# A change to a kernel

A Trainium2 kernel in Tile. Each change is traced through the code before it is run; then its result is given, and at the end why.

## The inputs

From the reference program:

~~~python
kernel_name = 'mk_xattn_ffn_d2_seqx_r8_7acc7f'
~~~

The reference program's inputs, by name, type and shape:

~~~text
x: float32 [8, 256, 128]
ctx_1024: float32 [8, 256, 128]
mask_Bx16xS2_ik1: int32 [8, 16, 256]
L0_xattn_Wq: float32 [128, 128]
L0_xattn_bq: float32 [128]
L0_xattn_Wk: float32 [128, 128]
L0_xattn_bk: float32 [128]
L0_xattn_Wv: float32 [128, 128]
L0_xattn_bv: float32 [128]
L0_ffn_W_router: float32 [128, 8]
L0_ffn_b_router: float32 [8]
L0_ffn_W1: float32 [8, 128, 512]
L0_ffn_b1: float32 [8, 512]
L0_ffn_W2: float32 [8, 512, 128]
L0_ffn_b2: float32 [8, 128]
L1_xattn_w_q: float32 [1024, 128]
L1_xattn_w_k: float32 [1024, 128]
L1_xattn_w_v: float32 [1024, 128]
L1_xattn_w_o: float32 [128, 1024]
L1_ffn_W_gate: float32 [128, 8]
L1_ffn_Wg: float32 [8, 128, 352]
L1_ffn_Wu: float32 [8, 128, 352]
L1_ffn_Wd: float32 [8, 352, 128]
~~~

## The kernel

This version passes the check below. Parts that the changes do not touch are left out, as marked.

~~~python
import math
from contextlib import ExitStack
import concourse.bass as bass
import concourse.tile as tile
from concourse import mybir
from concourse.bass import ts
from concourse.masks import make_identity
from concourse._compat import with_exitstack
F32 = mybir.dt.float32
I32 = mybir.dt.int32
BF16 = mybir.dt.bfloat16
AF = mybir.ActivationFunctionType
ALU = mybir.AluOpType
AX = mybir.AxisListType
P = 128
B = 8
S = 256
QT = S // P
D = 128
H = 16
DK0 = 8
DK1 = 64
E = 8
FF0 = 512
FF1 = 352
G = 512
GT = G // P
NG = B * S // G
T = B * S
NT = T // P
NJ = (2 * T + E * (P - 1)) // P
ROW = D + 1
XT = T + P
NX = E * XT + E * P
NEG = -1.0e9
HUGE = 1.0e30
HH = H // 2
NS = QT * HH
LAG = 14
NC = H * DK1 // P
NU = NC // 2
NPART = 3
R_MASK = NPART * NPART * DK0
R_MAX = R_MASK + 2
R_ALL = R_MAX + NPART
VP = 32
EPS = 1e-5
CH0 = [(c * P, P) for c in range(FF0 // P)]
# ... lines 49 to 78 left out
):
    nc = tc.nc
    cst = ctx.enter_context(tc.tile_pool(name="cst", bufs=1))
    kv = ctx.enter_context(tc.tile_pool(name="kv", bufs=2))
    wk = ctx.enter_context(tc.tile_pool(name="wk", bufs=2))
    sm = ctx.enter_context(tc.tile_pool(name="sm", bufs=2))
    dp = ctx.enter_context(tc.tile_pool(name="dp", bufs=3, space=bass.MemoryType.DRAM))
    dr = ctx.enter_context(tc.tile_pool(name="dr", bufs=1, space=bass.MemoryType.DRAM))
    ps = ctx.enter_context(tc.tile_pool(name="ps", bufs=2, space=bass.MemoryType.PSUM))
    ET = mybir.EngineType
    ctx.enter_context(tc.manual_schedule(engines={ET.PE, ET.Activation, ET.DVE, ET.SP}))
    def bank(tag, name, dt=F32):
        return ps.tile([P, 512 * 4 // mybir.dt.size(dt)], dt, tag=tag, name=name, bufs=1 if tag in ("pv", "y") else 2)
    writes = {}
    def after(dma, key):
        for w in writes.get(key, ()):
            tc.add_manual_dep(
                dma.ins, w.ins.name,
                mybir.DependencyInfo(mybir.DependencyClass.Sync, mybir.DependencyReason.DATA),
                reason="rows by index",
            )
        return dma
    def free(key, dma):
        tc.declare_no_dep(dma.ins, group=key, reason="disjoint rows")
        tc.add_to_no_dep_group(key, dma.ins)
        writes.setdefault(key, []).append(dma)
    side = []
    def tick():
        for g in list(side):
            if next(g, side) is side:
                side.remove(g)
    def drain():
        while side:
            tick()
    def load(shape, src, name, dt=F32, pool=cst, tag=None, bufs=None, eng=nc.sync):
        t = pool.tile(shape, dt, tag=tag or name, name=name, bufs=bufs)
        eng.dma_start(out=t, in_=src)
        return t
    xt = [cst.tile([P, D], F32, tag=f"x{i}", name=f"x{i}") for i in range(NT)]
    ct = [cst.tile([P, S], F32, tag=f"c{b}", name=f"c{b}") for b in range(B)]
    def load_x(i):
        nc.sync.dma_start(out=xt[i], in_=x[ts(i, P), :])
    def load_c(b):
        nc.sync.dma_start(out=ct[b], in_=ctxT[:, ts(b, S)])
    brow = cst.tile([1, 2, D], F32, tag="brow", name="brow")
    with nc.allow_non_contiguous_dma(reason="two rows of biases, once"):
        for i, src in enumerate((bq0, bk0)):
            nc.scalar.dma_start(
                out=brow[:, i, :].rearrange("o (d g j) -> o d g j", d=DK0, g=4),
                in_=src.rearrange("(o j z) g -> o z g j", o=1, z=32)[:, :DK0],
            )
    load_x(0)
    load_x(1)
    wq0_pad = load([P, 4, P], wq0, "wq0p", pool=wk, tag="g2", bufs=5)
    load_c(0)
    wk0_pad = load([P, 4, P], wk0, "wk0p", pool=wk, tag="g2", bufs=5)
    load_x(2)
    load_x(3)
    load_c(1)
    mask_sb = load([P, S], hash_k.rearrange("b (h s) -> (b h) s", s=S), "mask", dt=I32, pool=wk, tag="ns", bufs=4)
    wv0_sb = load([P, D], wv0, "wv0")
    bv0_sb = load([P, D], bv0.to_broadcast([P, D]), "bv0")
    wr0_sb = cst.tile([P, E], F32, tag="wr0", name="wr0")
    br0_sb = cst.tile([P, E], F32, tag="br0", name="br0")
    b2_sb = cst.tile([E, D], F32, tag="b2", name="b2")
    wr1_sb = cst.tile([P, E], F32, tag="wr1", name="wr1")
    w2_sb = cst.tile([P, E, len(CH0), D], F32, tag="w2", name="w2")
    wq1_sb = cst.tile([P, H * DK1], F32, tag="wq1", name="wq1")
    wk1_sb = cst.tile([P, H * DK1], F32, tag="wk1", name="wk1")
    wv1_sb = cst.tile([P, H * DK1], F32, tag="wv1", name="wv1")
    wo1_sb = cst.tile([P, NC, D], F32, tag="wo1", name="wo1")
    wa0 = dr.tile([E, D, FF0 + len(CH0)], F32, tag="wa0", name="wa0")
    def put(out, in_):
        return lambda: nc.sync.dma_start(out=out, in_=in_)
    later = []
    for b in range(2, B):
        later += [lambda i=b * QT + k: load_x(i) for k in range(QT)] + [lambda b=b: load_c(b)]
    later += [
        put(wr0_sb, wr0), put(br0_sb, br0.to_broadcast([P, E])), put(b2_sb, b2), put(wr1_sb, wr1),
    ]
    for e in range(E):
# ... lines 160 to 162 left out
    for c in range(2):
        for t, src in ((wk1_sb, wk1), (wv1_sb, wv1), (wq1_sb, wq1)):
            later.append(put(t[:, ts(c, 512)], src[:, ts(c, 512)]))
    later.append(put(wo1_sb, wo1.rearrange("(c p) d -> p c d", p=P)))
    def load_later():
        yield
        for f in later:
            f()
            yield
        with nc.allow_non_contiguous_dma(reason="rows of four biases, once"):
            nc.sync.dma_start(out=wa0[:, :, FF0:], in_=b1.rearrange("p (e c) -> e p c", e=E))
        yield
        b2q = cst.tile([E, NPART, D], BF16, tag="b2q", name="b2q")
        b2r = cst.tile([E, D], F32, tag="b2r", name="b2r")
        nc.vector.tensor_copy(b2q[:, 0, :], b2_sb)
        nc.vector.tensor_tensor(b2r, b2_sb, b2q[:, 0, :], ALU.subtract)
        nc.vector.tensor_copy(b2q[:, 1, :], b2r)
        nc.vector.tensor_tensor(b2q[:, 2, :], b2r, b2q[:, 1, :], ALU.subtract)
        yield
        for i in range(NPART):
            nc.sync.dma_start(out=b2p[i : i + 1, :], in_=b2q[:, i, :])
        for i in range(2):
            yield
            t = wk.tile([P, E, ROW], I32, tag="rows", name=f"blank{i}")
            nc.gpsimd.memset(t[:, :, :D], 0)
            nc.gpsimd.iota(t[:, :, D:], pattern=[[P, E]], base=2 * T + i * E * P, channel_multiplier=1)
            yield
            yield
            for to in ((xs[0][E * XT :, :], xs[1][E * XT :, :]), (blank,))[i]:
                nc.sync.dma_start(out=to.rearrange("(k p) w -> p k w", p=P), in_=t.bitcast(F32))
    ident = cst.tile([P, P], F32, tag="ident", name="ident")
    make_identity(nc, ident)
    one = cst.tile([1, 1], F32, tag="one", name="one")
    nc.gpsimd.memset(one, 1.0)
    mhalf = cst.tile([P, GT], F32, tag="mhalf", name="mhalf")
    nc.gpsimd.memset(mhalf, -0.5)
    ident_b = cst.tile([P, P], BF16, tag="identb", name="identb")
    nc.vector.tensor_copy(ident_b, ident)
    wq0_sb = cst.tile([P, D], F32, tag="wq0", name="wq0")
    wk0_sb = cst.tile([P, D], F32, tag="wk0", name="wk0")
    b2p = cst.tile([NPART, E * D], BF16, tag="b2p", name="b2p")
    xs = [dr.tile([NX, ROW], F32, tag=f"xs{l}", name=f"xs{l}") for l in range(2)]
    ys = [dr.tile([2 * T + 2 * E * P, D], F32, tag=f"ys{l}", name=f"ys{l}") for l in range(2)]
    blank = dr.tile([E * P, ROW], F32, tag="blank", name="blank")
    q9s, k9s, v0s = [], [], []
    for i in range(3):
        q9s.append(kv.tile([P, H, S], BF16, tag="q9", name=f"q9_{i}", bufs=3))
        k9s.append(kv.tile([P, H, S], BF16, tag="k9", name=f"k9_{i}", bufs=3))
    for i in range(4):
        v0s.append(kv.tile([P, QT, H, VP], F32, tag="v1", name=f"v0_{i}", bufs=4))
    ones = cst.tile([P, P], BF16, tag="ones", name="ones")
    upper = cst.tile([P, P], BF16, tag="upper", name="upper")
    dest = cst.tile([P, NT, 2], I32, tag="dest", name="dest")
    tile_no = cst.tile([P, 1], F32, tag="tno", name="tno")
    full = cst.tile([P, E, NT], F32, tag="full", name="full")
    upto = cst.tile([P, E, E], F32, tag="upto", name="upto")
    tri = cst.tile([P, S], F32, tag="tri", name="tri")
    rev = cst.tile([P, GT, E], F32, tag="rev", name="rev")
    pw = [cst.tile([P, NT, 2], F32, tag=f"pw{l}", name=f"pw{l}") for l in range(2)]
    taken = [cst.tile([P, NT + 1, E], F32, tag=f"tk{l}", name=f"tk{l}") for l in range(2)]
    def buffers(i):
        nc.gpsimd.memset(k9s[i], -1.0)
        nc.gpsimd.memset(v0s[i], 0.0)
        nc.gpsimd.memset(v0s[i][:, :, :, DK0 : DK0 + 1], 1.0)
    def constants():
        nc.gpsimd.memset(v0s[3], 0.0)
        nc.gpsimd.memset(v0s[3][:, :, :, DK0 : DK0 + 1], 1.0)
        nc.gpsimd.memset(ones, 1.0)
        nc.gpsimd.affine_select(
            out=upper, in_=ones, pattern=[[1, P]], compare_op=ALU.is_gt, fill=0.0,
            base=0, channel_multiplier=-1,
        )
        nc.gpsimd.iota(dest, pattern=[[P, NT], [T, 2]], base=0, channel_multiplier=1)
        nc.gpsimd.iota(tile_no, pattern=[[0, 1]], base=0, channel_multiplier=1, allow_small_or_imprecise_dtypes=True)
        nc.gpsimd.iota(
            full, pattern=[[XT, E], [P, NT]], base=0, channel_multiplier=0, allow_small_or_imprecise_dtypes=True
        )
        yield
        nc.gpsimd.memset(upto, 1.0)
        nc.gpsimd.affine_select(
            out=upto, in_=upto, pattern=[[1, E], [-1, E]], compare_op=ALU.is_ge, fill=0.0,
            base=0, channel_multiplier=0,
        )
        nc.gpsimd.memset(tri, 0.0)
        nc.gpsimd.affine_select(
            out=tri[:, P:], in_=tri[:, P:], pattern=[[-1, P]], compare_op=ALU.is_ge,
            fill=-HUGE, base=0, channel_multiplier=1,
        )
        for e in range(E):
            nc.gpsimd.memset(rev[:, :, e : e + 1], float(E - e))
        for l in range(2):
            nc.gpsimd.tensor_copy(taken[l][:, 0, :], full[:, :, 0])
        yield
    def norm_T(tiles, name, rows=None):
        n = len(tiles)
        mv = sm.tile([P, GT, 2], F32, tag="mv", name=f"mv{name}", bufs=3)
        for i, t in enumerate(tiles):
            st = sm.tile([P, 6], F32, tag="bn", name=f"st{name}_{i}", bufs=3)
# ... lines 261 to 264 left out
        ve = sm.tile([P, GT], F32, tag="ve", name=f"ve{name}", bufs=3)
        nc.vector.tensor_scalar(ve[:, :n], mv[:, :n, 1], EPS, None, ALU.add)
        rs = sm.tile([P, GT], F32, tag="rs", name=f"rs{name}", bufs=3)
# ... lines 268 to 271 left out
        for i, t in enumerate(tiles):
            if rows is None:
                xn = sm.tile([P, D], F32, tag="xn", name=f"xn{name}_{i}", bufs=4)
# ... lines 275 to 283 left out
        pt = bank("pt", f"np{name}")
        for i, xn in enumerate(xns):
            nc.tensor.transpose(pt[:, ts(i, P)], xn, ident)
        xnT = wk.tile([P, n * P], F32, tag=f"xnT{n}", name=f"xnT{name}", bufs=2 if n == QT else 1)
# ... lines 288 to 290 left out
    c0 = [{} for _ in range(B)]
    def prep0(b):
        q9, k9, v = q9s[b % 3], k9s[b % 3], v0s[b % 4]
        xnT = yield from norm_T(xt[b * QT : (b + 1) * QT], f"a{b}")
        pq = bank("pt", f"pq0_{b}")
        nc.tensor.matmul(pq[:, :S], lhsT=wq0_sb, rhs=xnT, start=True, stop=True)
        nc.tensor.matmul(pq[:, S:], lhsT=wk0_sb, rhs=ct[b], start=True, stop=True)
        f = wk.tile([P, 2, S], F32, tag="g2", name=f"qk{b}", bufs=5)
        nc.scalar.activation(f[:, 0, :], pq[:, :S], AF.Identity, bias=bqk[:, 0:1], scale=1.0 / math.sqrt(DK0))
        nc.scalar.activation(f[:, 1, :], pq[:, S:], AF.Identity, bias=bqk[:, 1:2])
        yield
        part = wk.tile([P, NPART, 2, S], BF16, tag="part", name=f"part{b}")
        rest = wk.tile([P, 2, S], F32, tag="g2", name=f"rest{b}", bufs=5)
        nc.gpsimd.tensor_copy(part[:, 0], f)
        nc.gpsimd.tensor_tensor(rest, f, part[:, 0], ALU.subtract)
        nc.gpsimd.tensor_copy(part[:, 1], rest)
        nc.gpsimd.tensor_tensor(part[:, 2], rest, part[:, 1], ALU.subtract)
        yield
        pv = bank("pt", f"pvp0_{b}")
        for t in range(QT):
            nc.tensor.matmul(pv[:, ts(t, D)], lhsT=ct[b][:, ts(t, P)], rhs=wv0_sb, start=True, stop=True)
        for t in range(QT):
            nc.vector.tensor_tensor(
                v[:, t, :, :DK0],
                pv[:, ts(t, D)].rearrange("p (h d) -> p h d", d=DK0),
                bv0_sb.rearrange("p (h d) -> p h d", d=DK0),
                ALU.add,
            )
        yield
        rows = dp.tile([2, R_MASK, H, S], BF16, tag="rows", name=f"rows{b}")
        for n, by in ((0, "(i j d) h s -> j (d h) i s"), (1, "(i j d) h s -> i (d h) j s")):
            to = rows[n].rearrange(by, i=NPART, j=NPART)
            for i in range(NPART):
                nc.sync.dma_start(out=to[i], in_=part[:, :, n, :])
                if i:
                    yield
        for t, k in ((q9, 0), (k9, 2)):
            for i in range(2):
                nc.sync.dma_start(
                    out=t[R_MASK + i : R_MASK + i + 1, :, :], in_=mrow[b * H : (b + 1) * H, k + i, :]
                )
            yield
        nc.sync.dma_start(out=q9[:R_MASK, :, :], in_=rows[0])
        nc.sync.dma_start(out=k9[:R_MASK, :, :], in_=rows[1])
        yield
    def scores(b, i):
        if i == 0:
            c0[b]["mx"] = sm.tile([P, QT, H], F32, tag="mx", name=f"mx{b}", bufs=3)
# ... lines 339 to 347 left out
    def maxima(b, hf):
        mx = c0[b]["mx"][:, :, ts(hf, HH)]
        m3 = sm.tile([P, QT, NPART, HH], BF16, tag="m3", name=f"m3_{b}_{hf}")
        rest = sm.tile([P, QT, HH], F32, tag="mrest", name=f"mrest{b}_{hf}")
        nc.vector.tensor_copy(m3[:, :, 0, :], mx)
        nc.vector.tensor_tensor(rest, mx, m3[:, :, 0, :], ALU.subtract)
        nc.vector.tensor_copy(m3[:, :, 1, :], rest)
        nc.vector.tensor_tensor(m3[:, :, 2, :], rest, m3[:, :, 1, :], ALU.subtract)
        yield
        pm = bank("pt", f"pm{b}_{hf}", BF16)
        for qt in range(QT):
            nc.tensor.transpose(
                pm[: NPART * HH, ts(qt, P)], m3[:, qt].rearrange("p r h -> p (r h)"), ident_b
            )
        mT = sm.tile([NPART * HH, S], BF16, tag="mT", name=f"mT{b}_{hf}")
        nc.scalar.copy(mT, pm[: NPART * HH, :S])
        yield
        for r in range(NPART):
            nc.sync.dma_start(
                out=q9s[b % 3][R_MAX + r : R_MAX + r + 1, ts(hf, HH), :], in_=mT[ts(r, HH), :]
            )
        yield
    def probs(b, h):
        st = bank("st", f"st{b}_{h}")
        for t in range(QT):
            nc.tensor.matmul(
                st[:, ts(t, S)], lhsT=k9s[b % 3][:R_ALL, h, ts(t, P)], rhs=q9s[b % 3][:R_ALL, h, :],
                start=True, stop=True,
            )
        pT = wk.tile([P, QT, S], F32, tag="pr", name=f"pT0_{b}_{h}", bufs=10)
        nc.scalar.activation(pT.rearrange("p t s -> p (t s)"), st, AF.Exp)
        c0[b][h] = pT
    def values0(b, g):
        if g % 2 == 0:
            c0[b]["o"] = bank(("pv", "y")[g // 2], f"o0_{b}_{g}").rearrange("p (g s) -> p g s", s=S)
        for t in range(QT):
            for j in range(4):
                h = 4 * g + j
                nc.tensor.matmul(
                    c0[b]["o"][32 * j : 32 * j + VP, g % 2, :], lhsT=v0s[b % 4][:, t, h, :],
                    rhs=c0[b][h][:, t, :], start=(t == 0), stop=(t == QT - 1),
                )
    def finish0(b, hf):
        o = c0[b]["o"].rearrange("p g s -> p (g s)")
        oT = wk.tile([P, 2, S], F32, tag="g2", name=f"oT0_{b}_{hf}", bufs=5)
        nc.vector.tensor_copy(oT.rearrange("p g s -> p (g s)"), o)
        yield
        pt = bank("pt", f"po0_{b}_{hf}")
        for t in range(QT):
            for i in range(2):
                nc.tensor.transpose(pt[:, ts(2 * t + i, P)], oT[:, i, ts(t, P)], ident)
        o = pt.rearrange("p (a z) -> p a z", z=VP)
        rd = sm.tile([P, H], F32, tag="rd", name=f"rd{b}_{hf}")
        nc.vector.reciprocal(rd, o[:, :, DK0])
        on = sm.tile([P, H, DK0], F32, tag="on", name=f"on{b}_{hf}")
        nc.vector.tensor_tensor(on, o[:, :, :DK0], rd.unsqueeze(2).to_broadcast([P, H, DK0]), ALU.mult)
        yield
        w = HH * DK0
        for t in range(QT):
            xi = xt[b * QT + t][:, ts(hf, w)]
            nc.vector.tensor_tensor(xi, xi, on[:, ts(t, HH), :].rearrange("p h d -> p (h d)"), ALU.add)
    def route(l, g):
        name = f"{l}_{g}"
        wr, br = ((wr0_sb, br0_sb), (wr1_sb, None))[l]
        tiles = slice(g * GT, (g + 1) * GT)
        rows = wk.tile([P, GT, 2, ROW], F32, tag="rows", name=f"rows{name}")
        nc.gpsimd.tensor_copy(rows[:, :, :, D].bitcast(I32), dest[:, tiles, :])
        xnT = yield from norm_T(xt[tiles], f"r{name}", rows)
        pl = bank("pt", f"pl{name}")
        for i in range(GT):
            nc.tensor.matmul(pl[:, ts(i, E)], lhsT=xnT[:, ts(i, P)], rhs=wr, start=True, stop=True)
        def s8(tag):
            return sm.tile([P, GT, E], F32, tag=tag, name=f"{tag}{name}", bufs=1)
        def s1(tag):
            return sm.tile([P, GT], F32, tag=tag, name=f"{tag}{name}", bufs=1)
        def over(t):
            return t.unsqueeze(2).to_broadcast([P, GT, E])
        lg = s8("lg")
        logits = pl[:, : GT * E].rearrange("p (t e) -> p t e", e=E)
        if br is None:
            nc.vector.tensor_copy(lg, logits)
        else:
            nc.vector.tensor_tensor(lg, logits, br.unsqueeze(1).to_broadcast([P, GT, E]), ALU.add)
        oh = sm.tile([P, 2, GT, E], F32, tag="oh", name=f"oh{name}", bufs=1)
        def first_max(src, k):
            m, cand, c = s1(f"m{k}"), s8(f"ca{k}"), s1(f"c{k}")
            nc.vector.tensor_reduce(m, src, AX.X, ALU.max)
            nc.vector.tensor_tensor(cand, src, over(m), ALU.is_equal)
            nc.vector.tensor_tensor(cand, cand, rev, ALU.mult)
            nc.vector.tensor_reduce(c, cand, AX.X, ALU.max)
            nc.vector.tensor_tensor(oh[:, k], rev, over(c), ALU.is_equal)
            return m
        m1 = first_max(lg, 0)
        yield
        rest = s8("rest")
        nc.vector.scalar_tensor_tensor(rest, oh[:, 0], -HUGE, lg, ALU.mult, ALU.add)
        m2 = first_max(rest, 1)
        both = sm.tile([P, GT, E], BF16, tag="both", name=f"both{name}")
        nc.vector.tensor_tensor(both, oh[:, 0], oh[:, 1], ALU.add)
        d, ex, den = s1("d"), s1("ex"), s1("den")
        nc.vector.tensor_tensor(d, m2, m1, ALU.subtract)
        nc.scalar.activation(ex, d, AF.Exp)
        yield
        pr = bank("pt", f"pr{name}")[:, : 2 * GT * E].rearrange("p (a t e) -> p a t e", a=2, e=E)
# ... lines 452 to 456 left out
        for i in range(GT):
            k = g * GT + i
            nc.vector.tensor_tensor(taken[l][:, k + 1, :], taken[l][:, k, :], pr[:, 1, i, :], ALU.add)
        rank = s8("rank")
        nc.vector.tensor_tensor(rank, pr[:, 0], taken[l][:, tiles, :], ALU.add)
        slot = sm.tile([P, 2, GT, E], F32, tag="slot", name=f"slot{name}", bufs=1)
        nc.vector.tensor_tensor(slot, oh, rank.unsqueeze(1).to_broadcast([P, 2, GT, E]), ALU.mult)
        at = sm.tile([P, 2, GT], F32, tag="at", name=f"at{name}", bufs=1)
        nc.vector.tensor_reduce(at, slot, AX.X, ALU.add)
        ati = sm.tile([P, 2, GT], I32, tag="ati", name=f"ati{name}", bufs=2)
        nc.vector.tensor_copy(ati, at)
        for i in range(GT):
            for k in range(2):
                to = bass.IndirectOffsetOnAxis(ap=ati[:, k, i : i + 1], axis=0)
# ... lines 471 to 480 left out
    def table(l):
        n = taken[l][:, NT, :]
        last = sm.tile([P, E], I32, tag="last", name=f"last{l}")
        nc.vector.tensor_copy(last, n)
        has = sm.tile([P, E, NT], F32, tag="has", name=f"has{l}", bufs=1)
        nc.vector.tensor_tensor(has, n.unsqueeze(2).to_broadcast([P, E, NT]), full, ALU.is_gt)
        nt = sm.tile([P, E], F32, tag="nt", name=f"nt{l}")
        nc.vector.tensor_reduce(nt, has, AX.X, ALU.add)
        cum = sm.tile([P, E, E], F32, tag="cum", name=f"cum{l}", bufs=1)
        nc.vector.tensor_tensor(cum, nt.unsqueeze(1).to_broadcast([P, E, E]), upto, ALU.mult)
        end = sm.tile([P, E], F32, tag="end", name=f"end{l}")
        nc.vector.tensor_reduce(end, cum, AX.X, ALU.add)
        past = sm.tile([P, 2, E], F32, tag="past", name=f"past{l}")
        nc.vector.tensor_scalar(past[:, 0, :], end, tile_no, None, ALU.is_le)
        nc.vector.tensor_tensor(past[:, 1, :], past[:, 0, :], nt, ALU.mult)
        ek = sm.tile([P, 2], F32, tag="ek", name=f"ek{l}")
        nc.vector.tensor_reduce(ek, past, AX.X, ALU.add)
        k = sm.tile([P, 2], F32, tag="k", name=f"k{l}")
        nc.vector.tensor_scalar(k[:, 0:1], ek[:, 1:2], tile_no, -float(P), ALU.subtract, ALU.mult)
        tab = sm.tile([P, 2], I32, tag="tab", name=f"tab{l}")
        nc.vector.scalar_tensor_tensor(tab[:, 1:2], ek[:, 0:1], float(XT), k[:, 0:1], ALU.mult, ALU.add)
        nc.vector.tensor_scalar(tab[:, 0:1], ek[:, 0:1], float(E - 1), None, ALU.min)
        for i in range(E):
            row = nc.sync.value_load(last[0:1, i : i + 1], min_val=0, max_val=NX - P)
            free(f"xs{l}", nc.sync.dma_start(out=xs[l][bass.ds(row, P), :], in_=blank[ts(i, P), :]))
        return tab
    def experts(l, tab):
        ch = (CH0, CH1)[l]
        w2nd = second[l].rearrange("p e c d -> p (e c d)")
        regs, tiles = {}, {}
        def look_up(j):
            e = nc.sync.value_load(tab[j : j + 1, 0:1], min_val=0, max_val=E - 1)
            row = nc.sync.value_load(tab[j : j + 1, 1:2], min_val=0, max_val=NX - P)
            pe = nc.tensor.value_load(tab[j : j + 1, 0:1], min_val=0, max_val=E - 1)
            regs[j] = (e, row, pe)
        def fetch(j):
            e, row, _ = regs[j]
            xj = wk.tile([P, ROW], F32, tag="xj", name=f"xj{l}_{j}", bufs=8)
            after(nc.sync.dma_start(out=xj, in_=xs[l][bass.ds(row, P), :]), f"xs{l}")
            ws = []
            for i, src in enumerate(((wa0,), (wg, wu))[l]):
                wj = wk.tile([P, FF0 + len(CH0)], F32, tag="pr", name=f"wj{l}_{j}_{i}", bufs=10)[:, : src.shape[2]]
                nc.sync.dma_start(out=wj, in_=src[bass.ds(e, 1), :, :].rearrange("o p w -> p (o w)"))
                ws.append(wj)
            tiles[j] = {"x": xj, "w": ws}
        def flip(j):
            pt = bank("pt", f"px{l}_{j}")[:, :P]
            nc.tensor.transpose(pt, tiles[j]["x"][:, :D], ident)
            xT = wk.tile([P, P], F32, tag="xT", name=f"xT{l}_{j}", bufs=3)
            (nc.vector.tensor_copy if l == 0 else nc.scalar.copy)(xT, pt)
            tiles[j]["xT"] = xT
        def hidden(j):
            xT, ws = tiles[j]["xT"], tiles[j]["w"]
            h = wk.tile([P, len(ch), P], F32, tag="g2", name=f"h{l}_{j}", bufs=5)
            ph = bank("sc", f"ph{l}_{j}")
            for c, (o, n) in enumerate(ch):
                nc.tensor.matmul(ph[:n, ts(c, P)], lhsT=ws[0][:, o : o + n], rhs=xT, start=True, stop=True)
                bias = ws[0][:, FF0 + c : FF0 + c + 1] if l == 0 else None
                if l == 0 and c % 2 == 0:
                    nc.scalar.activation(h[:, c, :], ph[:, ts(c, P)], AF.Relu, bias=bias)
                elif l == 0:
                    nc.vector.tensor_scalar(h[:, c, :], ph[:, ts(c, P)], bias, 0.0, ALU.add, ALU.max)
            if l == 1:
                pu = bank("st", f"pu{l}_{j}")
                for c, (o, n) in enumerate(ch):
                    nc.tensor.matmul(pu[:n, ts(c, P)], lhsT=ws[1][:, o : o + n], rhs=xT, start=True, stop=True)
                k, n = len(ch) - 1, ch[-1][1]
                s = wk.tile([P, len(ch), P], F32, tag="ns", name=f"s{l}_{j}", bufs=4)
                for part, cols in ((slice(0, P), slice(0, k)), (slice(0, n), slice(k, k + 1))):
# ... lines 550 to 556 left out
        def result(j):
# ... lines 558 to 567 left out
            yj = wk.tile([P, D], F32, tag="yj", name=f"yj{l}_{j}", bufs=3)
# ... lines 569 to 577 left out
        for j in range(NJ + 1):
# ... lines 579 to 586 left out
            if j + ahead < NJ:
                fetch(j + ahead)
            tick()
    def combine(l, b):
        y = wk.tile([P, 2, QT, D], F32, tag="pr", name=f"yy{l}_{b}", bufs=10)
        for k in range(2):
            src = ys[l][k * T + b * S : k * T + (b + 1) * S, :].rearrange("(t p) d -> p t d", p=P)
            after(nc.sync.dma_start(out=y[:, k], in_=src), f"ys{l}")
        yield
        for i in range(QT):
            t = b * QT + i
            for k in range(2):
                nc.vector.scalar_tensor_tensor(
                    xt[t], y[:, k, i, :], pw[l][:, t, k : k + 1], xt[t], ALU.mult, ALU.add
                )
            if l == 1:
                nc.sync.dma_start(out=out[ts(t, P), :], in_=xt[t])
    c1 = [{} for _ in range(B)]
    def project(b, w, which):
        c = c1[b]
        pb = bank("pt", f"p{which}1_{b}_{w}")
        if which == "v":
            hf, t = divmod(w, 2)
            if t == 0:
                c["v", hf] = kv.tile([P, QT, 512], F32, tag="v1", name=f"v1_{b}_{hf}", bufs=4)
# ... lines 612 to 614 left out
        if w == 0:
            c[which] = kv.tile([P, NC, S], F32, tag=which + "9", name=f"{which}1_{b}", bufs=3)
# ... lines 617 to 619 left out
        to = c[which][:, 2 * w : 2 * w + 2, :].rearrange("p c s -> p (c s)")
# ... lines 621 to 624 left out
    def norm1(b):
        c1[b]["xnT"] = yield from norm_T(xt[b * QT : (b + 1) * QT], f"b{b}")
    def keys_values(b):
        for w in range(NU):
            project(b, w, "k")
            yield
            project(b, w, "v")
            yield
    units = [{} for _ in range(B * NU)]
    def scores1(k):
# ... lines 635 to 649 left out
        u["sum"] = sm.tile([P, 8], F32, tag="sum", name=f"sum{k}", bufs=4)
        u["p"] = []
    def least(k, i):
        u = units[k]
        s = u["s"][divmod(i, 2)]
        ns = wk.tile([P, S + P], F32, tag="ns", name=f"ns{k}_{i}", bufs=4)
        nm = sm.tile([P, 2], F32, tag="nm", name=f"nm{k}_{i}", bufs=4)
        for a, (o, n) in enumerate(((0, S), (S, P))):
            nc.vector.tensor_tensor_reduce(
                out=ns[:, o : o + n], in0=s[:, o : o + n], in1=tri[:, S - n :], scale=-1.0, scalar=3.0e38,
                op0=ALU.add, op1=ALU.min, accum_out=nm[:, a : a + 1],
            )
        u["n", i] = (ns, nm)
    def exps(k, i):
        u = units[k]
        ns, nm = u.pop(("n", i))
        p = wk.tile([P, S + P], F32, tag="pr", name=f"p1_{k}_{i}", bufs=10)
        for a, (o, n) in enumerate(((0, S), (S, P))):
            nc.scalar.activation(
                p[:, o : o + n], ns[:, o : o + n], AF.Exp, bias=nm[:, a : a + 1], scale=-1.0,
                accum_out=u["sum"][:, 2 * i + a : 2 * i + a + 1],
            )
        u["p"].append(p)
    def normalise(k):
        u = units[k]
        rd = sm.tile([P, 8], F32, tag="rd1", name=f"rd1_{k}", bufs=2)
        nc.vector.reciprocal(rd, u["sum"])
        for i in range(4):
            for a, (o, n) in enumerate(((0, S), (S, P))):
                p = u["p"][i][:, o : o + n]
                nc.gpsimd.tensor_scalar(p, p, rd[:, 2 * i + a : 2 * i + a + 1], None, ALU.mult)
    def flip1(k, z):
        u = units[k]
        if z == 0:
            u["pT"] = wk.tile([P, 12, P], F32, tag="pT", name=f"pT1_{k}", bufs=2)
        pt = bank("pt", f"pt1_{k}_{z}")
        for n in range(4):
            i, m = divmod(4 * z + n, 3)
            nc.tensor.transpose(pt[:, ts(n, P)], u["p"][i][:, (S, 0, P)[m] :][:, :P], ident)
        to = u["pT"][:, 4 * z : 4 * z + 4, :].rearrange("p a q -> p (a q)")
        (nc.vector.tensor_copy if z == 1 else nc.scalar.copy)(to, pt)
    def values1(k):
        b, w = divmod(k, NU)
        u = units[k]
        o = bank("pv", f"o1_{k}").rearrange("p (a s) -> p a s", s=S)
        v = c1[b]["v", w // 2]
        for a in range(2):
            for t in range(QT):
                for r in range(2):
                    i = 2 * a + r
                    cols = ts(4 * (w % 2) + i, DK1)
                    pT = u["pT"][:, 3 * i + 2 * t : 3 * i + 2 + t, :].rearrange("p a q -> p (a q)")
                    nc.tensor.matmul(
                        o[DK1 * r : DK1 * (r + 1), a, t * P :], lhsT=v[:, t, cols], rhs=pT,
                        start=(t == 0), stop=True, skip_group_check=True,
                    )
        oT = wk.tile([P, 2, S], F32, tag="g2", name=f"oT1_{k}", bufs=5)
        nc.vector.tensor_copy(oT.rearrange("p a s -> p (a s)"), o.rearrange("p a s -> p (a s)"))
        c1[b].setdefault("oT", []).append(oT)
    def output(b, qt):
        y = bank("y", f"y1_{b}_{qt}")[:, :D]
        for c in range(NC):
            nc.tensor.matmul(
                y, lhsT=c1[b]["oT"][c // 2][:, c % 2, ts(qt, P)], rhs=wo1_sb[:, c, :],
                start=(c == 0), stop=(c == NC - 1),
            )
        xi = xt[b * QT + qt]
        nc.vector.tensor_tensor(xi, y, xi, ALU.add)
    def attention1():
        n = B * NU
        for k in range(n + 4):
# ... lines 721 to 741 left out
            if 0 <= bo < B and wo in (0, 1):
                output(bo, wo)
                if wo == 1 and bo % 2 == 1 and bo + 1 < B:
                    side.append(route(1, bo // 2))
# ... lines 746 to 755 left out
    bqk = cst.tile([P, 2], F32, tag="bqk", name="bqk")
# ... lines 757 to 761 left out
    mrow = wk.tile([P, 4, S], BF16, tag="ns", name="mrow", bufs=4)
    first = prep0(0)
    next(first)
    nc.vector.tensor_scalar(mrow[:, 0, :], mask_sb, NEG, None, ALU.mult)
    nc.vector.tensor_scalar(mrow[:, 1, :], mask_sb, -NEG, NEG, ALU.mult, ALU.add)
    nc.vector.tensor_scalar(mrow[:, 2, :], mask_sb, -1.0, 1.0, ALU.mult, ALU.add)
    nc.vector.tensor_copy(mrow[:, 3, :], mask_sb)
    for i in range(2):
        buffers(i)
    side.append(first)
    for _ in range(3):
        tick()
    side.append(prep0(1))
    drain()
    buffers(2)
    side += [constants(), load_later()]
    for n in range(NS * B + LAG + 24):
        b, i = divmod(n, NS)
# ... lines 780 to 784 left out
        if r == 0 and 0 <= g < 4 * B:
            values0(*divmod(g, 4))
            if g % 2:
                side.append(finish0(g // 4, g % 4 // 2))
        if i in (HH, 0) and HH <= n <= NS * B:
            side.append(maxima((n - 1) // NS, 1 if i == 0 else 0))
        if i == 10 and b + 2 < B:
            side.append(prep0(b + 2))
        if i == 6 and b in (3, 5, 7):
            side.append(route(0, (b - 3) // 2))
        if n == NS * B + 12:
            side.append(keys_values(0))
        tick()
    second = {0: w2_sb}
    side.append(route(0, NG - 1))
    drain()
    experts(0, table(0))
    second[1] = cst.tile([P, E, len(CH1), D], F32, tag="w2", name="wd")
    for b in range(B):
# ... lines 804 to 812 left out
    for c, (o, m) in enumerate(CH1):
        nc.sync.dma_start(out=second[1][:m, :, c, :], in_=wd[:, o : o + m, :].rearrange("e p d -> p e d"))
    attention1()
    side.append(route(1, NG - 1))
    drain()
    experts(1, table(1))
    for b in range(B):
        side.append(combine(1, b))
# ... lines 821 to 832 left out
    mask = a["mask_Bx16xS2_ik1"]
# ... lines 834 to 860 left out
def kernel(**inputs):
# ... lines 862 to 865 left out
    for name, v in _layout(inputs).items():
        arrays[f"in_{name}"] = v
        args.append(nc.dram_tensor(f"in_{name}", v.shape, mybir.dt.from_np(v.dtype), kind="ExternalInput").ap())
    args.append(nc.dram_tensor("out_0", (B * S, D), F32, kind="ExternalOutput").ap())
# ... lines 870 to 874 left out
~~~

## The check

Each version is built for the chip and then run in the instruction-level simulator with its race detector on. The run must end, and the outputs must be finite and agree with the reference within bounds. A version can fail by a data race, a semaphore race, a deadlock, NaN or inf, wrong values, a read of memory that it has not written, or a refusal by the build. The simulator fills memory that was never written with NaN and refuses most reads of bytes that still belong to an earlier tile. Tile gives a tile its slot at its first write; tiles of one tag take their slots in the order in which the code first writes them, while other ready work may be reordered; a deadlock over slots is found when the kernel is built.

## Change 1, to the kernel above

~~~diff
--- before.py
+++ after.py
@@ -36,7 +36,7 @@
 HUGE = 1.0e30
 HH = H // 2
 NS = QT * HH
-LAG = 14
+LAG = 15
 NC = H * DK1 // P
 NU = NC // 2
 NPART = 3
@@ -120,7 +120,7 @@
         nc.sync.dma_start(out=xt[i], in_=x[ts(i, P), :])
     def load_c(b):
         nc.sync.dma_start(out=ct[b], in_=ctxT[:, ts(b, S)])
-    brow = cst.tile([1, 2, D], F32, tag="brow", name="brow")
+    brow = wk.tile([1, 2, D], F32, tag="xnT4", name="brow", bufs=1)
     with nc.allow_non_contiguous_dma(reason="two rows of biases, once"):
         for i, src in enumerate((bq0, bk0)):
             nc.scalar.dma_start(
@@ -130,14 +130,17 @@
     load_x(0)
     load_x(1)
     wq0_pad = load([P, 4, P], wq0, "wq0p", pool=wk, tag="g2", bufs=5)
+    mask_sb = load([P, S], hash_k.rearrange("b (h s) -> (b h) s", s=S), "mask", dt=I32, pool=wk, tag="ns", bufs=4)
     load_c(0)
     wk0_pad = load([P, 4, P], wk0, "wk0p", pool=wk, tag="g2", bufs=5)
     load_x(2)
     load_x(3)
     load_c(1)
-    mask_sb = load([P, S], hash_k.rearrange("b (h s) -> (b h) s", s=S), "mask", dt=I32, pool=wk, tag="ns", bufs=4)
     wv0_sb = load([P, D], wv0, "wv0")
     bv0_sb = load([P, D], bv0.to_broadcast([P, D]), "bv0")
+    load_x(4)
+    load_x(5)
+    load_c(2)
     wr0_sb = cst.tile([P, E], F32, tag="wr0", name="wr0")
     br0_sb = cst.tile([P, E], F32, tag="br0", name="br0")
     b2_sb = cst.tile([E, D], F32, tag="b2", name="b2")
@@ -148,10 +151,11 @@
     wv1_sb = cst.tile([P, H * DK1], F32, tag="wv1", name="wv1")
     wo1_sb = cst.tile([P, NC, D], F32, tag="wo1", name="wo1")
     wa0 = dr.tile([E, D, FF0 + len(CH0)], F32, tag="wa0", name="wa0")
+    wa1 = dr.tile([E, D, 2 * FF1], F32, tag="wa1", name="wa1")
     def put(out, in_):
         return lambda: nc.sync.dma_start(out=out, in_=in_)
     later = []
-    for b in range(2, B):
+    for b in range(3, B):
         later += [lambda i=b * QT + k: load_x(i) for k in range(QT)] + [lambda b=b: load_c(b)]
     later += [
         put(wr0_sb, wr0), put(br0_sb, br0.to_broadcast([P, E])), put(b2_sb, b2), put(wr1_sb, wr1),
@@ -164,6 +168,9 @@
         for t, src in ((wk1_sb, wk1), (wv1_sb, wv1), (wq1_sb, wq1)):
             later.append(put(t[:, ts(c, 512)], src[:, ts(c, 512)]))
     later.append(put(wo1_sb, wo1.rearrange("(c p) d -> p c d", p=P)))
+    for e in range(E):
+        for i, src in enumerate((wg, wu)):
+            later.append(put(wa1[e, :, i * FF1 : (i + 1) * FF1], src[e]))
     def load_later():
         yield
         for f in later:
@@ -173,7 +180,7 @@
             nc.sync.dma_start(out=wa0[:, :, FF0:], in_=b1.rearrange("p (e c) -> e p c", e=E))
         yield
         b2q = cst.tile([E, NPART, D], BF16, tag="b2q", name="b2q")
-        b2r = cst.tile([E, D], F32, tag="b2r", name="b2r")
+        b2r = wk.tile([E, D], F32, tag="xT", name="b2r", bufs=3)
         nc.vector.tensor_copy(b2q[:, 0, :], b2_sb)
         nc.vector.tensor_tensor(b2r, b2_sb, b2q[:, 0, :], ALU.subtract)
         nc.vector.tensor_copy(b2q[:, 1, :], b2r)
@@ -220,8 +227,12 @@
     rev = cst.tile([P, GT, E], F32, tag="rev", name="rev")
     pw = [cst.tile([P, NT, 2], F32, tag=f"pw{l}", name=f"pw{l}") for l in range(2)]
     taken = [cst.tile([P, NT + 1, E], F32, tag=f"tk{l}", name=f"tk{l}") for l in range(2)]
+    minus = cst.tile([H, S], BF16, tag="minus", name="minus")
+    nc.gpsimd.memset(minus, -1.0)
+    def for_maxima(i):
+        for r in range(R_MAX, R_ALL):
+            nc.sync.dma_start(out=k9s[i][r : r + 1, :, :], in_=minus)
     def buffers(i):
-        nc.gpsimd.memset(k9s[i], -1.0)
         nc.gpsimd.memset(v0s[i], 0.0)
         nc.gpsimd.memset(v0s[i][:, :, :, DK0 : DK0 + 1], 1.0)
     def constants():
@@ -299,12 +310,13 @@
         nc.scalar.activation(f[:, 0, :], pq[:, :S], AF.Identity, bias=bqk[:, 0:1], scale=1.0 / math.sqrt(DK0))
         nc.scalar.activation(f[:, 1, :], pq[:, S:], AF.Identity, bias=bqk[:, 1:2])
         yield
-        part = wk.tile([P, NPART, 2, S], BF16, tag="part", name=f"part{b}")
+        part = wk.tile([P, NPART, 2, S], BF16, tag="pT", name=f"part{b}")
         rest = wk.tile([P, 2, S], F32, tag="g2", name=f"rest{b}", bufs=5)
-        nc.gpsimd.tensor_copy(part[:, 0], f)
-        nc.gpsimd.tensor_tensor(rest, f, part[:, 0], ALU.subtract)
-        nc.gpsimd.tensor_copy(part[:, 1], rest)
-        nc.gpsimd.tensor_tensor(part[:, 2], rest, part[:, 1], ALU.subtract)
+        eng = nc.vector if b < 2 else nc.gpsimd
+        eng.tensor_copy(part[:, 0], f)
+        eng.tensor_tensor(rest, f, part[:, 0], ALU.subtract)
+        eng.tensor_copy(part[:, 1], rest)
+        eng.tensor_tensor(part[:, 2], rest, part[:, 1], ALU.subtract)
         yield
         pv = bank("pt", f"pvp0_{b}")
         for t in range(QT):
@@ -317,19 +329,22 @@
                 ALU.add,
             )
         yield
-        rows = dp.tile([2, R_MASK, H, S], BF16, tag="rows", name=f"rows{b}")
-        for n, by in ((0, "(i j d) h s -> j (d h) i s"), (1, "(i j d) h s -> i (d h) j s")):
-            to = rows[n].rearrange(by, i=NPART, j=NPART)
-            for i in range(NPART):
-                nc.sync.dma_start(out=to[i], in_=part[:, :, n, :])
-                if i:
-                    yield
+        for _ in range(6 if b >= 2 else 0):
+            yield
         for t, k in ((q9, 0), (k9, 2)):
             for i in range(2):
                 nc.sync.dma_start(
                     out=t[R_MASK + i : R_MASK + i + 1, :, :], in_=mrow[b * H : (b + 1) * H, k + i, :]
                 )
             yield
+        rows = dp.tile([2, R_MASK, H, S], BF16, tag="rows", name=f"rows{b}")
+        for n, by in ((0, "(i j d) h s -> j (d h) i s"), (1, "(i j d) h s -> i (d h) j s")):
+            to = rows[n].rearrange(by, i=NPART, j=NPART)
+            eng = nc.scalar if b == 0 and n == 1 else nc.sync
+            for i in range(NPART):
+                eng.dma_start(out=to[i], in_=part[:, :, n, :])
+                if i:
+                    yield
         nc.sync.dma_start(out=q9[:R_MASK, :, :], in_=rows[0])
         nc.sync.dma_start(out=k9[:R_MASK, :, :], in_=rows[1])
         yield
@@ -374,9 +389,10 @@
                 st[:, ts(t, S)], lhsT=k9s[b % 3][:R_ALL, h, ts(t, P)], rhs=q9s[b % 3][:R_ALL, h, :],
                 start=True, stop=True,
             )
-        pT = wk.tile([P, QT, S], F32, tag="pr", name=f"pT0_{b}_{h}", bufs=10)
+        if h % 4 == 0:
+            c0[b][h // 4] = wk.tile([P, 4, QT, S], F32, tag="pr", name=f"pT0_{b}_{h}", bufs=3)
+        pT = c0[b][h // 4][:, h % 4]
         nc.scalar.activation(pT.rearrange("p t s -> p (t s)"), st, AF.Exp)
-        c0[b][h] = pT
     def values0(b, g):
         if g % 2 == 0:
             c0[b]["o"] = bank(("pv", "y")[g // 2], f"o0_{b}_{g}").rearrange("p (g s) -> p g s", s=S)
@@ -385,7 +401,7 @@
                 h = 4 * g + j
                 nc.tensor.matmul(
                     c0[b]["o"][32 * j : 32 * j + VP, g % 2, :], lhsT=v0s[b % 4][:, t, h, :],
-                    rhs=c0[b][h][:, t, :], start=(t == 0), stop=(t == QT - 1),
+                    rhs=c0[b][g][:, j, t, :], start=(t == 0), stop=(t == QT - 1),
                 )
     def finish0(b, hf):
         o = c0[b]["o"].rearrange("p g s -> p (g s)")
@@ -406,20 +422,20 @@
         for t in range(QT):
             xi = xt[b * QT + t][:, ts(hf, w)]
             nc.vector.tensor_tensor(xi, xi, on[:, ts(t, HH), :].rearrange("p h d -> p (h d)"), ALU.add)
-    def route(l, g):
-        name = f"{l}_{g}"
+    def route(l, t0, GT):
+        name = f"{l}_{t0}"
         wr, br = ((wr0_sb, br0_sb), (wr1_sb, None))[l]
-        tiles = slice(g * GT, (g + 1) * GT)
-        rows = wk.tile([P, GT, 2, ROW], F32, tag="rows", name=f"rows{name}")
+        tiles = slice(t0, t0 + GT)
+        rows = wk.tile([P, G // P, 2, ROW], F32, tag="rows", name=f"rows{name}")[:, :GT]
         nc.gpsimd.tensor_copy(rows[:, :, :, D].bitcast(I32), dest[:, tiles, :])
         xnT = yield from norm_T(xt[tiles], f"r{name}", rows)
         pl = bank("pt", f"pl{name}")
         for i in range(GT):
             nc.tensor.matmul(pl[:, ts(i, E)], lhsT=xnT[:, ts(i, P)], rhs=wr, start=True, stop=True)
         def s8(tag):
-            return sm.tile([P, GT, E], F32, tag=tag, name=f"{tag}{name}", bufs=1)
+            return sm.tile([P, GT, E], F32, tag=tag + str(GT), name=f"{tag}{name}", bufs=1)
         def s1(tag):
-            return sm.tile([P, GT], F32, tag=tag, name=f"{tag}{name}", bufs=1)
+            return sm.tile([P, GT], F32, tag=tag + str(GT), name=f"{tag}{name}", bufs=1)
         def over(t):
             return t.unsqueeze(2).to_broadcast([P, GT, E])
         lg = s8("lg")
@@ -428,21 +444,21 @@
             nc.vector.tensor_copy(lg, logits)
         else:
             nc.vector.tensor_tensor(lg, logits, br.unsqueeze(1).to_broadcast([P, GT, E]), ALU.add)
-        oh = sm.tile([P, 2, GT, E], F32, tag="oh", name=f"oh{name}", bufs=1)
+        oh = sm.tile([P, 2, GT, E], F32, tag=f"oh{GT}", name=f"oh{name}", bufs=1)
         def first_max(src, k):
             m, cand, c = s1(f"m{k}"), s8(f"ca{k}"), s1(f"c{k}")
             nc.vector.tensor_reduce(m, src, AX.X, ALU.max)
             nc.vector.tensor_tensor(cand, src, over(m), ALU.is_equal)
-            nc.vector.tensor_tensor(cand, cand, rev, ALU.mult)
+            nc.vector.tensor_tensor(cand, cand, rev[:, :GT], ALU.mult)
             nc.vector.tensor_reduce(c, cand, AX.X, ALU.max)
-            nc.vector.tensor_tensor(oh[:, k], rev, over(c), ALU.is_equal)
+            nc.vector.tensor_tensor(oh[:, k], rev[:, :GT], over(c), ALU.is_equal)
             return m
         m1 = first_max(lg, 0)
         yield
         rest = s8("rest")
         nc.vector.scalar_tensor_tensor(rest, oh[:, 0], -HUGE, lg, ALU.mult, ALU.add)
         m2 = first_max(rest, 1)
-        both = sm.tile([P, GT, E], BF16, tag="both", name=f"both{name}")
+        both = sm.tile([P, GT, E], BF16, tag=f"both{GT}", name=f"both{name}")
         nc.vector.tensor_tensor(both, oh[:, 0], oh[:, 1], ALU.add)
         d, ex, den = s1("d"), s1("ex"), s1("den")
         nc.vector.tensor_tensor(d, m2, m1, ALU.subtract)
@@ -455,15 +471,15 @@
                 start=True, stop=True,
             )
         for i in range(GT):
-            k = g * GT + i
+            k = t0 + i
             nc.vector.tensor_tensor(taken[l][:, k + 1, :], taken[l][:, k, :], pr[:, 1, i, :], ALU.add)
         rank = s8("rank")
         nc.vector.tensor_tensor(rank, pr[:, 0], taken[l][:, tiles, :], ALU.add)
-        slot = sm.tile([P, 2, GT, E], F32, tag="slot", name=f"slot{name}", bufs=1)
+        slot = sm.tile([P, 2, GT, E], F32, tag=f"slot{GT}", name=f"slot{name}", bufs=1)
         nc.vector.tensor_tensor(slot, oh, rank.unsqueeze(1).to_broadcast([P, 2, GT, E]), ALU.mult)
-        at = sm.tile([P, 2, GT], F32, tag="at", name=f"at{name}", bufs=1)
+        at = sm.tile([P, 2, GT], F32, tag=f"at{GT}", name=f"at{name}", bufs=1)
         nc.vector.tensor_reduce(at, slot, AX.X, ALU.add)
-        ati = sm.tile([P, 2, GT], I32, tag="ati", name=f"ati{name}", bufs=2)
+        ati = sm.tile([P, 2, GT], I32, tag=f"ati{GT}", name=f"ati{name}", bufs=2)
         nc.vector.tensor_copy(ati, at)
         for i in range(GT):
             for k in range(2):
@@ -501,28 +517,32 @@
         nc.vector.scalar_tensor_tensor(tab[:, 1:2], ek[:, 0:1], float(XT), k[:, 0:1], ALU.mult, ALU.add)
         nc.vector.tensor_scalar(tab[:, 0:1], ek[:, 0:1], float(E - 1), None, ALU.min)
         for i in range(E):
-            row = nc.sync.value_load(last[0:1, i : i + 1], min_val=0, max_val=NX - P)
-            free(f"xs{l}", nc.sync.dma_start(out=xs[l][bass.ds(row, P), :], in_=blank[ts(i, P), :]))
+            eng = (nc.sync, nc.scalar)[i % 2]
+            row = eng.value_load(last[0:1, i : i + 1], min_val=0, max_val=NX - P)
+            free(f"xs{l}", eng.dma_start(out=xs[l][bass.ds(row, P), :], in_=blank[ts(i, P), :]))
         return tab
     def experts(l, tab):
         ch = (CH0, CH1)[l]
         w2nd = second[l].rearrange("p e c d -> p (e c d)")
         regs, tiles = {}, {}
         def look_up(j):
-            e = nc.sync.value_load(tab[j : j + 1, 0:1], min_val=0, max_val=E - 1)
-            row = nc.sync.value_load(tab[j : j + 1, 1:2], min_val=0, max_val=NX - P)
-            pe = nc.tensor.value_load(tab[j : j + 1, 0:1], min_val=0, max_val=E - 1)
+            def get(i, eng, hi):
+                return nc.values_load(
+                    tab[j : j + 1, i : i + 1], engines=(eng,), min_val=0, max_val=hi,
+                    skip_runtime_bounds_check_because="table() keeps it in range for any counts",
+                )
+            e, row, pe = get(0, ET.SP, E - 1), get(1, ET.SP, NX - P), get(0, ET.PE, E - 1)
             regs[j] = (e, row, pe)
         def fetch(j):
             e, row, _ = regs[j]
-            xj = wk.tile([P, ROW], F32, tag="xj", name=f"xj{l}_{j}", bufs=8)
+            xj = wk.tile([P, ROW], F32, tag="xj", name=f"xj{l}_{j}", bufs=12)
             after(nc.sync.dma_start(out=xj, in_=xs[l][bass.ds(row, P), :]), f"xs{l}")
-            ws = []
-            for i, src in enumerate(((wa0,), (wg, wu))[l]):
-                wj = wk.tile([P, FF0 + len(CH0)], F32, tag="pr", name=f"wj{l}_{j}_{i}", bufs=10)[:, : src.shape[2]]
-                nc.sync.dma_start(out=wj, in_=src[bass.ds(e, 1), :, :].rearrange("o p w -> p (o w)"))
-                ws.append(wj)
-            tiles[j] = {"x": xj, "w": ws}
+            src = (wa0, wa1)[l]
+            if j % 2 == 0:
+                tiles["w"] = wk.tile([P, 2, 2 * FF1], F32, tag="pr", name=f"wj{l}_{j}", bufs=3)
+            wj = tiles["w"][:, j % 2, : src.shape[2]]
+            nc.sync.dma_start(out=wj, in_=src[bass.ds(e, 1), :, :].rearrange("o p w -> p (o w)"))
+            tiles[j] = {"x": xj, "w": wj}
         def flip(j):
             pt = bank("pt", f"px{l}_{j}")[:, :P]
             nc.tensor.transpose(pt, tiles[j]["x"][:, :D], ident)
@@ -530,20 +550,21 @@
             (nc.vector.tensor_copy if l == 0 else nc.scalar.copy)(xT, pt)
             tiles[j]["xT"] = xT
         def hidden(j):
-            xT, ws = tiles[j]["xT"], tiles[j]["w"]
+            xT, wj = tiles[j]["xT"], tiles[j]["w"]
             h = wk.tile([P, len(ch), P], F32, tag="g2", name=f"h{l}_{j}", bufs=5)
             ph = bank("sc", f"ph{l}_{j}")
             for c, (o, n) in enumerate(ch):
-                nc.tensor.matmul(ph[:n, ts(c, P)], lhsT=ws[0][:, o : o + n], rhs=xT, start=True, stop=True)
-                bias = ws[0][:, FF0 + c : FF0 + c + 1] if l == 0 else None
-                if l == 0 and c % 2 == 0:
+                nc.tensor.matmul(ph[:n, ts(c, P)], lhsT=wj[:, o : o + n], rhs=xT, start=True, stop=True)
+            for c in range(len(ch) if l == 0 else 0):
+                bias = wj[:, FF0 + c : FF0 + c + 1]
+                if c % 2 == 0:
                     nc.scalar.activation(h[:, c, :], ph[:, ts(c, P)], AF.Relu, bias=bias)
-                elif l == 0:
+                else:
                     nc.vector.tensor_scalar(h[:, c, :], ph[:, ts(c, P)], bias, 0.0, ALU.add, ALU.max)
             if l == 1:
                 pu = bank("st", f"pu{l}_{j}")
                 for c, (o, n) in enumerate(ch):
-                    nc.tensor.matmul(pu[:n, ts(c, P)], lhsT=ws[1][:, o : o + n], rhs=xT, start=True, stop=True)
+                    nc.tensor.matmul(pu[:n, ts(c, P)], lhsT=wj[:, FF1 + o : FF1 + o + n], rhs=xT, start=True, stop=True)
                 k, n = len(ch) - 1, ch[-1][1]
                 s = wk.tile([P, len(ch), P], F32, tag="ns", name=f"s{l}_{j}", bufs=4)
                 for part, cols in ((slice(0, P), slice(0, k)), (slice(0, n), slice(k, k + 1))):
@@ -588,7 +609,7 @@
                 fetch(j + ahead)
             tick()
     def combine(l, b):
-        y = wk.tile([P, 2, QT, D], F32, tag="pr", name=f"yy{l}_{b}", bufs=10)
+        y = wk.tile([P, 2, QT, D], F32, tag="pr", name=f"yy{l}_{b}", bufs=3)
         for k in range(2):
             src = ys[l][k * T + b * S : k * T + (b + 1) * S, :].rearrange("(t p) d -> p t d", p=P)
             after(nc.sync.dma_start(out=y[:, k], in_=src), f"ys{l}")
@@ -648,7 +669,7 @@
                         start=True, stop=True,
                     )
         u["sum"] = sm.tile([P, 8], F32, tag="sum", name=f"sum{k}", bufs=4)
-        u["p"] = []
+        u["p"] = wk.tile([P, 4, S + P], F32, tag="pr", name=f"p1_{k}", bufs=3)
     def least(k, i):
         u = units[k]
         s = u["s"][divmod(i, 2)]
@@ -663,21 +684,20 @@
     def exps(k, i):
         u = units[k]
         ns, nm = u.pop(("n", i))
-        p = wk.tile([P, S + P], F32, tag="pr", name=f"p1_{k}_{i}", bufs=10)
+        p = u["p"][:, i, :]
         for a, (o, n) in enumerate(((0, S), (S, P))):
             nc.scalar.activation(
                 p[:, o : o + n], ns[:, o : o + n], AF.Exp, bias=nm[:, a : a + 1], scale=-1.0,
                 accum_out=u["sum"][:, 2 * i + a : 2 * i + a + 1],
             )
-        u["p"].append(p)
     def normalise(k):
         u = units[k]
         rd = sm.tile([P, 8], F32, tag="rd1", name=f"rd1_{k}", bufs=2)
         nc.vector.reciprocal(rd, u["sum"])
-        for i in range(4):
-            for a, (o, n) in enumerate(((0, S), (S, P))):
-                p = u["p"][i][:, o : o + n]
-                nc.gpsimd.tensor_scalar(p, p, rd[:, 2 * i + a : 2 * i + a + 1], None, ALU.mult)
+        rd = rd.rearrange("p (i a) -> p i a", a=2)
+        for a, (o, n) in enumerate(((0, S), (S, P))):
+            p = u["p"][:, :, o : o + n]
+            nc.gpsimd.tensor_tensor(p, p, rd[:, :, a : a + 1].to_broadcast([P, 4, n]), ALU.mult)
     def flip1(k, z):
         u = units[k]
         if z == 0:
@@ -685,7 +705,7 @@
         pt = bank("pt", f"pt1_{k}_{z}")
         for n in range(4):
             i, m = divmod(4 * z + n, 3)
-            nc.tensor.transpose(pt[:, ts(n, P)], u["p"][i][:, (S, 0, P)[m] :][:, :P], ident)
+            nc.tensor.transpose(pt[:, ts(n, P)], u["p"][:, i, (S, 0, P)[m] :][:, :P], ident)
         to = u["pT"][:, 4 * z : 4 * z + 4, :].rearrange("p a q -> p (a q)")
         (nc.vector.tensor_copy if z == 1 else nc.scalar.copy)(to, pt)
     def values1(k):
@@ -741,8 +761,9 @@
                 least(k, 3)
             if 0 <= bo < B and wo in (0, 1):
                 output(bo, wo)
-                if wo == 1 and bo % 2 == 1 and bo + 1 < B:
-                    side.append(route(1, bo // 2))
+                if wo == 1 and (bo % 2 == 1 or bo == B - 2) and bo + 1 < B:
+                    m = QT if bo == B - 2 else GT
+                    side.append(route(1, QT * (bo + 1) - m, m))
             if flips:
                 values1(k - 2)
             if here:
@@ -762,18 +783,22 @@
     mrow = wk.tile([P, 4, S], BF16, tag="ns", name="mrow", bufs=4)
     first = prep0(0)
     next(first)
+    next(first)
+    next(first)
     nc.vector.tensor_scalar(mrow[:, 0, :], mask_sb, NEG, None, ALU.mult)
     nc.vector.tensor_scalar(mrow[:, 1, :], mask_sb, -NEG, NEG, ALU.mult, ALU.add)
     nc.vector.tensor_scalar(mrow[:, 2, :], mask_sb, -1.0, 1.0, ALU.mult, ALU.add)
     nc.vector.tensor_copy(mrow[:, 3, :], mask_sb)
-    for i in range(2):
+    side.append(first)
+    tick()
+    tick()
+    for i in range(3):
         buffers(i)
-    side.append(first)
-    for _ in range(3):
-        tick()
+    tick()
     side.append(prep0(1))
     drain()
-    buffers(2)
+    for i in range(3):
+        for_maxima(i)
     side += [constants(), load_later()]
     for n in range(NS * B + LAG + 24):
         b, i = divmod(n, NS)
@@ -788,15 +813,17 @@
                 side.append(finish0(g // 4, g % 4 // 2))
         if i in (HH, 0) and HH <= n <= NS * B:
             side.append(maxima((n - 1) // NS, 1 if i == 0 else 0))
-        if i == 10 and b + 2 < B:
+        if i == 2 and b + 2 < B:
             side.append(prep0(b + 2))
         if i == 6 and b in (3, 5, 7):
-            side.append(route(0, (b - 3) // 2))
-        if n == NS * B + 12:
+            side.append(route(0, 2 * (b - 3), GT))
+        if n == NS * B + 6:
+            side.append(route(0, NT - 2 * QT, QT))
+        if n == NS * B + 8:
             side.append(keys_values(0))
         tick()
     second = {0: w2_sb}
-    side.append(route(0, NG - 1))
+    side.append(route(0, NT - QT, QT))
     drain()
     experts(0, table(0))
     second[1] = cst.tile([P, E, len(CH1), D], F32, tag="w2", name="wd")
@@ -813,7 +840,7 @@
     for c, (o, m) in enumerate(CH1):
         nc.sync.dma_start(out=second[1][:m, :, c, :], in_=wd[:, o : o + m, :].rearrange("e p d -> p e d"))
     attention1()
-    side.append(route(1, NG - 1))
+    side.append(route(1, NT - QT, QT))
     drain()
     experts(1, table(1))
     for b in range(B):
~~~

### Trace

1. Hunks in order.
- LAG 14→15.
- `brow` moves to wk tag "xnT4" (bufs 1).
- The mask load moves earlier; x4, x5, c2 are loaded up front and `later` starts at batch 3.
- New DRAM tile `wa1`, filled by 16 puts in `later`.
- `b2r` moves to tag "xT" (3).
- The `k9s` memset goes; `minus` and `for_maxima` write rows 74..76.
- `part` moves to tag "pT" (2) and is made on DVE for b<2.
- prep0: six extra yields for b≥2, mask rows before `rows`, one store set on the ACT queue.
- Tag "pr": groups of four heads, bufs 3.
- `route(l, t0, GT)` with per-size tags.
- `table` alternates SP and ACT.
- `values_load`; xj bufs 12; paired weights from `wa1`.
- yy bufs 3; one `p` tile per unit; `normalise` merged.
- Start-up order, prep0 at i==2, routes split, keys_values at +8.

2. Who writes k9 now that `nc.gpsimd.memset(k9s[i], -1.0)` is gone? R_MASK=3*3*8=72, R_MAX=74, R_ALL=77. Rows 0..71 come from `k9[:R_MASK] <- rows[1]`, 72..73 from mrow, 74..76 from `for_maxima(i)` for i=0,1,2. `probs` reads `[:R_ALL]`, so 77 rows, all written. `for_maxima` is emitted after `drain()` and before the loop, hence before every `probs`. Later prep0 calls touch rows 0..73 only, so the -1 rows persist. `minus` is memset before it is copied. Its [16,256] into [1,16,256] is the form the mrow DMA has.

3. Does the memset in `buffers` erase v values that prep0(0) has already written? There are three `next(first)` and two ticks, so five advances, before `buffers(0..2)`. With y yields in norm_T (body partly left out), f is advance y+1, part y+2, the pv add y+3. The add falls after `buffers` if y≥3. With y=3 it is advance 6, exactly the tick after `buffers`. The printed lines do not show y; this stays open and is compared with step 4. mrow is computed before advance y+4, which reads it. prep0(1) starts after `buffers`.

4. Does prep0(b+2), now at i==2, overwrite q9s/k9s[(b-1)%3] while batch b-1 is in use? Tick t falls in step n=16b+1+t. Six yields take ticks y+4..y+9, so the first q9 mask write is tick y+10, n=16b+11+y; k9 is one step later. If `probs` runs at n-LAG (left out), head 15 of b-1 is at n=16(b-1)+15+15=16b+14. `tick()` ends the step, after probs. y≥3 is again enough, and y=3 puts the write in step 16b+14, just behind. Two independent placements both fit y=3 exactly. The rest of prep0 ends near 16b+20 with y=3, before scores(b+2) at 16b+32. Being later in code order, the q9 write receives Tile's write-after-read wait.

5. Are x and c present? prep0(2) starts at n=2; x4, x5, c2 are loaded up front. prep0(3) starts at n=18; its three loads are ticks 1..3 of load_later. v0s[3] is zeroed in the first advance of `constants`, n=0. v0s[(b+2)%4] is rewritten at about n=16b+7. values0 of b-2 ends at 16b-5+c, where c is its delay behind the first head of its group. The old ten single slots already asked for c≤9 without PE waits in code order, so this ends by 16b+4.

6. Can the three "pr" groups be exhausted in layer 0? Group g+3 begins 12 heads after group g, while values0(g) comes c≤9 steps after. It is emitted earlier, so ACT's wait is met by earlier PE work. Keys agree: writer `c0[b][h // 4]`, reader `c0[b][g][:, j, t, :]` with h=4g+j.

7. Layer-0 routes: starts 0, 4, 8 (four tiles), then 12 at n=134 and 14 after the loop (two each): 16 tiles. finish0(6,1) begins at 15+c+108=123+c and adds into x two ticks later, at most n=134, ahead of route in the side list. route(0,8) at 118 against 109+c gives the same margin. Layer 1: bo=1,3,5 give 0,4,8; bo=6 gives 12 with m=2; the last is 14. `taken[k+1]` therefore runs in order unless the hidden yields depend on tile count; the starts lie several steps apart. Tags such as "lg4" and "lg2" never mix shapes. `rev[:, :GT]` matches the shape.

8. Experts: NJ=(4096+1016)//128=39. Pairs 0..19, the last half used. An even j allocates `[P,2,704]`; the odd j fills the other half; every read lies inside the written 516 or 704 columns. `wa1` halves are [0,352) and [352,704), and `wj[:, FF1+o:...]` reads the second. The puts finish by the drain before experts(0). Is there a slot cycle? Pair p waits for hidden(2p-5). `ahead` is left out, but the PE work waited on needs only earlier fetches on SP, so a deep prefetch waits rather than closing a cycle. xj with 12 slots is looser than before.

9. Combine with bufs 3: a fourth y load on SP waits for DVE reads of the first y, which depend only on loads already issued. Attention1: unit k writes one p tile and needs unit k-3 flipped. The old ten slots needed the first tiles of k-2 by exps(k,2), so the margin is similar; the exact loop is left out. The index 2i+a is preserved.

10. Table: row loads on SP and ACT, each register on its own engine. Blank ranges stay disjoint because XT=T+P, and `free` adds every DMA to `writes`, so `after` waits for both queues. The Trainium skill's DMA page says that queues give no order, only the completion semaphore; `after` uses a Sync edge. The tail write into xs is an ordinary tracked DMA.

11. Shared tags: brow (xnT4) dies when bqk is formed, long before route at n=54. part takes pT's slots before attention1 uses them. Two "rows" slots serve route(0,0) and the blanks near ticks 55..67; the uses before each reuse are already emitted. keys_values at 136 takes k9 and v1 slots whose readers, batches 4..6, ended by about n=132.

12. Space per partition: pr 3*8192=24576 against 10*2064=20640, +3936; xj about +2.1 KiB; minus +512; size-2 tags about +1 KiB. Against that, part -6144, brow -1024, b2r -512. Roughly level.

13. Forecast: nothing fails on printed lines. The riskiest access is the early mask write into q9s[(b+2)%3]; `for _ in range(6 if b >= 2 else 0)` closes it if norm_T yields at least three times, as the start-up order also implies. Remaining doubt lies in those hidden yields and in the `values_load` call.

Verdict before the run: it passes the check (chance of passing: 75 in 100).

### Result

The version passed the check. It also gave the right result on a Trainium2 chip.

## Why change 1 passed

A near version was refused by the build:

~~~text
ValueError: Not enough space for pool "wk" with 85.5 kb per partition, max_allocated=0 in MemoryType.SB. There was 83.8125 kb per partition left
  Pool allocated at kernel.py:83
  line 898, in kernel: kernel_body(tc, *args)
~~~

From that version to this one (the hunks that bear on the fault; 2 others are left out):

~~~diff
--- before.py
+++ after.py
@@ -121,5 +121,5 @@
     def load_c(b):
         nc.sync.dma_start(out=ct[b], in_=ctxT[:, ts(b, S)])
-    brow = cst.tile([1, 2, D], F32, tag="brow", name="brow")
+    brow = wk.tile([1, 2, D], F32, tag="xnT4", name="brow", bufs=1)
     with nc.allow_non_contiguous_dma(reason="two rows of biases, once"):
         for i, src in enumerate((bq0, bk0)):
@@ -181,5 +181,5 @@
         yield
         b2q = cst.tile([E, NPART, D], BF16, tag="b2q", name="b2q")
-        b2r = cst.tile([E, D], F32, tag="b2r", name="b2r")
+        b2r = wk.tile([E, D], F32, tag="xT", name="b2r", bufs=3)
         nc.vector.tensor_copy(b2q[:, 0, :], b2_sb)
         nc.vector.tensor_tensor(b2r, b2_sb, b2q[:, 0, :], ALU.subtract)
@@ -191,5 +191,5 @@
         for i in range(2):
             yield
-            t = wk.tile([P, E, ROW], I32, tag=f"rows{GT}", name=f"blank{i}")
+            t = wk.tile([P, E, ROW], I32, tag="rows", name=f"blank{i}")
             nc.gpsimd.memset(t[:, :, :D], 0)
             nc.gpsimd.iota(t[:, :, D:], pattern=[[P, E]], base=2 * T + i * E * P, channel_multiplier=1)
@@ -311,5 +311,5 @@
         nc.scalar.activation(f[:, 1, :], pq[:, S:], AF.Identity, bias=bqk[:, 1:2])
         yield
-        part = wk.tile([P, NPART, 2, S], BF16, tag="part", name=f"part{b}")
+        part = wk.tile([P, NPART, 2, S], BF16, tag="pT", name=f"part{b}")
         rest = wk.tile([P, 2, S], F32, tag="g2", name=f"rest{b}", bufs=5)
         eng = nc.vector if b < 2 else nc.gpsimd
@@ -427,5 +427,5 @@
         wr, br = ((wr0_sb, br0_sb), (wr1_sb, None))[l]
         tiles = slice(t0, t0 + GT)
-        rows = wk.tile([P, GT, 2, ROW], F32, tag=f"rows{GT}", name=f"rows{name}")
+        rows = wk.tile([P, G // P, 2, ROW], F32, tag="rows", name=f"rows{name}")[:, :GT]
         nc.gpsimd.tensor_copy(rows[:, :, :, D].bitcast(I32), dest[:, tiles, :])
         xnT = yield from norm_T(xt[tiles], f"r{name}", rows)
~~~

The tightest place is SBUF space. The near version asked for 85.5 kb in `wk` with 83.8125 kb left, 1.6875 kb (1728 bytes) too much. The rule is in the message: a pool must fit in what remains per partition.

The differing lines free far more than that. By the printed shapes, before padding:
- `brow` leaves `cst`: 2\*128\*4 = 1024 bytes. `b2r` leaves it too: 512. That gives `wk` 1536 bytes more, not enough alone.
- `part` drops its own tag: 3\*2\*256\*2 = 3072, times two slots = 6144. It fits the 12\*128\*4 = 6144-byte slots of `pT`.
- `rows` keeps one tag for both route sizes through `[P, G // P, 2, ROW]` and `[:, :GT]`, sparing two slots of 2\*2\*129\*4 = 2064, or 4128.

Either of the last two would cover the shortfall alone. Together `wk` falls to about 75.5 kb against 85.3 kb left.

Sharing is sound by lifetime. `brow` fits the 2048-byte `xnT4` slot, which is next wanted by the four-tile route at n=54, after `bqk` is made. The `pT` slots are not wanted until `attention1`. `b2r` fits the 512-byte `xT` slot, first used by `experts`.

The trace in hindsight. The forecast was right. Step 12 with step 11 came nearest: step 12 lists `part`, `brow` and `b2r` as savings, and step 11 closes the slot lifetimes of `brow` and `part`, though not that of `b2r`. Step 12 never set its balance against a limit. It rightly has no entry for the single "rows" tag, which the kernel before the change already had. Step 13 named the mask write as the riskiest access instead.

Step 5 is false: "its three loads are ticks 1..3 of load_later". The generator opens with a bare `yield`, so the loads fall at advances 2 to 4, n=1..3, still before n=18.

Steps 3 and 4 rested on the left-out yields of norm_T, and step 4 also on the unseen place of `probs`. The pass settles that norm_T yields at least three times for `buffers` not to erase v.

To carry over. When a change enlarges a pool's slots or gives a tag one variant per size, add the bytes of every new and every shared tag against the space left, and check that each guest tile fits its host slot and, where the tag has no other slot free, is dead before the host tag is next written.
